# A change to a kernel

A Trainium2 kernel in raw Bass. Each change is traced through the code before it is run; then its result is given, and at the end why.

## The inputs

From the reference program:

~~~python
kernel_name = 'mk_dlrm_tower_d1_rec_r8_107fd1'
~~~

The reference program's inputs, by name, type and shape:

~~~text
dense_ctx: float32 [2048, 16]
ids: int32 [2048, 39]
tbl_0: float32 [125000, 64]
tbl_1: float32 [1250, 64]
tbl_2: float32 [1000, 64]
tbl_3: float32 [1000, 64]
tbl_4: float32 [1000, 64]
tbl_5: float32 [1000, 64]
tbl_6: float32 [1250, 64]
tbl_7: float32 [1250, 64]
tbl_8: float32 [1250, 64]
tbl_9: float32 [1000, 64]
tbl_10: float32 [1000, 64]
tbl_11: float32 [1250, 64]
tbl_12: float32 [1000, 64]
tbl_13: float32 [125000, 64]
tbl_14: float32 [12500, 64]
tbl_15: float32 [1250, 64]
tbl_16: float32 [1250, 64]
tbl_17: float32 [12500, 64]
tbl_18: float32 [125000, 64]
tbl_19: float32 [1000, 64]
tbl_20: float32 [1250, 64]
tbl_21: float32 [1000, 64]
tbl_22: float32 [12500, 64]
tbl_23: float32 [12500, 64]
tbl_24: float32 [1250, 64]
tbl_25: float32 [1250, 64]
tbl_26: float32 [1000, 64]
tbl_27: float32 [1250, 64]
tbl_28: float32 [1250, 64]
tbl_29: float32 [1250, 64]
tbl_30: float32 [1250, 64]
tbl_31: float32 [1250, 64]
tbl_32: float32 [12500, 64]
tbl_33: float32 [1250, 64]
tbl_34: float32 [1000, 64]
tbl_35: float32 [1250, 64]
tbl_36: float32 [1000, 64]
tbl_37: float32 [12500, 64]
tbl_38: float32 [12500, 64]
W_top1: float32 [144, 512]
b_top1: float32 [512]
W_top2: float32 [512, 256]
b_top2: float32 [256]
W_top3: float32 [256, 1]
L0_rec_inner_w: float32 [128, 39]
~~~

## The kernel

This version passes the check below.

~~~python
from contextlib import ExitStack
import concourse.bass as bass
import numpy as np
from concourse import mybir
F32 = mybir.dt.float32
BF16 = mybir.dt.bfloat16
F16 = mybir.dt.float16
F32R = mybir.dt.float32r
I32 = mybir.dt.int32
ALU = mybir.AluOpType
ACT = mybir.ActivationFunctionType
AX = mybir.AxisListType
P = 128
B, F, E, U = 2048, 39, 64, 128
D, H1, H2 = 16, 512, 256
TB = 128
NB = 2 * TB
STEPS = B // NB
KP = 125
PAIR_CH = [8] * 6 + [10] * 3
PAIRS = len(PAIR_CH)
N_ONEHOT = 2 * PAIRS
MAX_CH = max(PAIR_CH)
PARTS = 3
J = 3
EG = 22
PITCH = J * EG
KT = J * F
G = 4
UNITS = -(-EG // G)
SIZE = [min(G, EG - G * u) for u in range(UNITS)]
SIDES = 2
STEP_UNITS = SIDES * UNITS
ORDER = [(u, (j,)) for u in range(UNITS - 1) for j in range(J)] + [(UNITS - 1, (0, 1))]
QUADS = len(ORDER) // 2
LAST_QUAD = [max(n for n, o in enumerate(ORDER) if o[0] == u) // 2 for u in range(UNITS)]
XR = 3
XS = 3
MOVES = 3
SQ = 2
SUMS = QUADS // 2
SUM_E = E // SUMS
OHR = 3
STAGES = 4
DUP = 2
IDR = 3
JOBS = [
    ("look", (0, 0), -0.9), ("look", (0, 1), -0.5), ("look", (1, 0), 1.4), ("look", (1, 1), 1.9),
    ("mlp", 0, 3), ("look", (2, 0), 3.8), ("look", (2, 1), 4.3), ("look", (3, 0), 6), ("look", (3, 1), 6.5),
    ("mlp", 1, 7.2), ("look", (4, 0), 8.4), ("look", (4, 1), 8.9), ("mlp", 2, 10), ("look", (5, 0), 10.6),
    ("look", (5, 1), 11.1), ("mlp", 3, 11.8), ("look", (6, 0), 12.8), ("look", (6, 1), 13.3),
    ("look", (7, 0), 15), ("look", (7, 1), 15.5), ("look", (8, 0), 17.2), ("look", (8, 1), 17.7),
]
assert len(JOBS) % 2 == 0
LEAD = 5.2
START = -4
WIDE = (slice(0, 112), slice(112, KP))
HALF = EG // SIDES
PAIR_AT = [[HALF * h + HALF * n / len(ORDER) for n in range(len(ORDER))] for h in range(SIDES)]
TURN_AT = [[max(PAIR_AT[h][3 * u] - LEAD, HALF * h + 0.3 * u - 3.6) for u in range(UNITS)] for h in range(SIDES)]
TURN_LAG = 0.2
HIGH_LAG = -0.1
LOW_LAG = 0.5
STACK_LAG = 0.6
IDX_AT = 1.5
DENSE_AT = 12
DENSE_HIGH_LAG = 1.5
DENSE_LOW_LAG = 2
QUAD_AT = [[PAIR_AT[h][2 * q + 1] + 0.4 for q in range(QUADS)] for h in range(SIDES)]
SQUARE_LAG = 0.1
ADD_LAG = 0.6
JOB_LAG = 0.4
FILL_LAG = 0.6
READ_LAG = -0.2
HOT_LEAD = 2.7
HOT_AT = [at - HOT_LEAD for kind, what, at in JOBS if kind == "look" and what[1] == 0]
IDS_LAG = 0.4
IDS_AT = [HOT_AT[k - IDR] + IDS_LAG if k >= IDR else HOT_AT[k - IDR + PAIRS] - EG + IDS_LAG for k in range(PAIRS)]
def mlp_jobs(s):
    for n, (kind, part, at) in enumerate(JOBS):
        if kind == "mlp":
            yield n, max(at, EG - 0.6) if part >= 2 and isinstance(s, int) and s == STEPS - 1 else at
def last_in_ring(n, ring, slot):
    return max(m for m in range(n) if m % ring == slot)
def timetable(rows, s):
    steps = [(at + k * EG, k, name, n) for k in (-1, 0, 1) for at, name, n in rows(s + k)
             if START <= at + k * EG < START + EG]
    return [step[1:] for step in sorted(steps, key=lambda step: step[0])]
LOOKS = 2 * PAIRS
MLP_READS = [2, 4, 6, 7]
MLPS = MLP_READS[-1]
def build(nc, tables, ids, ids_by_field, dense_t, w_t, w1, b1, w2, b2, w3, out):
    with ExitStack() as ctx:
        def sb(name, shape, dt):
            return ctx.enter_context(nc.sbuf_tensor(name, shape, dt))
        def pb(name, shape, dt):
            return ctx.enter_context(nc.psum_tensor(name, shape, dt))
        def sem(name):
            return ctx.enter_context(nc.semaphore(name))
        x_all = sb("x_all", [P, 4, F * PITCH], F32)
        x = [x_all[:, k, :] for k in range(4)]
        x_slots = [t.rearrange("p (f c) -> p f c", c=PITCH) for t in x]
        stage = [x_all[0:KP, 2:4, :].rearrange("p k c -> p (k c)")[:, k * 2 * MAX_CH * E:][:, 0:2 * ch * E]
                 .rearrange("p (q c e) -> p q c e", q=2, c=ch)
                 for k, ch in [(n % STAGES, ch) for n, ch in enumerate(PAIR_CH)]]
        idx = [sb(f"idx{k}", [P, F], I32) for k in range(4)]
        idh = [sb(f"idh{k}", [KP, DUP, 2, NB], F16) for k in range(IDR)]
        onehot = [sb(f"onehot{k}", [KP, MAX_CH, 2, NB], BF16) for k in range(OHR)]
        table = [sb(f"table{k}", [KP, 2, ch, PARTS, E], BF16) for k, ch in enumerate(PAIR_CH)]
        row_no = {ch: sb(f"row_no{ch}", [KP, ch], F32) for ch in sorted(set(PAIR_CH))}
        xh = sb("xh", [KT, XR, TB * G], F32R)
        xl = sb("xl", [KT, XR, TB * G], F32R)
        xs = [sb(f"xs{k}", [3 * F, J, TB * G], F32R) for k in range(XS)]
        ws = sb("ws", [3 * F, U], F32R)
        ident = sb("ident", [P, P], F32)
        sq = [sb(f"sq{k}", [P, TB, SUM_E], F32) for k in range(SQ)]
        ids_all = sq[0][0:PAIRS * STEPS, 0:2 * NB // SUM_E, :].rearrange("p b e -> p (b e)").bitcast(I32)
        ids_low = sq[1][0:PAIRS * STEPS, 0:DUP * NB // SUM_E, :].rearrange("p b e -> p (b e)").bitcast(F16).rearrange("p (d c) -> p d c", d=DUP)
        z_part = sb("z_part", [P, TB, SUMS], F32)
        z = [sb(f"z{k}", [P, NB], F32) for k in range(2)]
        dense = sb("dense", [P, NB], F32R)
        dense_f = sb("dense_f", [P, NB], F32)
        y = [sb(f"y{k}", [1, NB], F32) for k in range(2)]
        w1z = sb("w1z", [P, H1], F32)
        w1d = sb("w1d", [P, H1], F32R)
        w2s = sb("w2s", [P, H1 // P, H2], F32)
        w3s = sb("w3s", [P, H2 // P], F32)
        b1s = sb("b1s", [P, H1 // P], F32)
        b2s = sb("b2s", [P, H2 // P], F32)
        h1 = sb("h1", [P, H1 // P, NB], F32)
        w1d_f = h1[0:D, 0:2, :].rearrange("p k c -> p (k c)")
        h2 = sb("h2", [P, H2 // P, NB], F32)
        w3t = h2[0:3 * F, 0, 0:U]
        wl3 = h2[0:3 * F, 0, U:2 * U].bitcast(F32R)
        ones = h2[:, 1, 0:P]
        delta = [pb(f"delta{k}", [P, 4 * NB], F32) for k in range(2)]
        turned = [pb(f"turned{k}", [P, TB * G], F32) for k in range(2)]
        side = [pb(f"side{k}", [P, 512], F32) for k in range(2)]
        idx_in = [sem(f"idx_in{k}") for k in range(4)]
        gathered = [sem(f"gathered{k}") for k in range(4)]
        ids_in = sem("ids_in")
        ids_cast = sem("ids_cast")
        ids_out = sem("ids_out")
        idh_in = [sem(f"idh_in{k}") for k in range(IDR)]
        tables_in = [sem(f"tables_in{k}") for k in range(PAIRS)]
        wj_in = sem("wj_in")
        mlp_in = sem("mlp_in")
        rest_in = sem("rest_in")
        stored = [sem(f"stored{k}") for k in range(2)]
        pads_zero = sem("pads_zero")
        ones_set = sem("ones_set")
        dense_zero = sem("dense_zero")
        ident_set = sem("ident_set")
        rows_set = sem("rows_set")
        part1 = sem("part1")
        rest1 = sem("rest1")
        part2 = sem("part2")
        split = sem("split")
        hot = sem("hot")
        looked = sem("looked")
        filled = sem("filled")
        turned_up = sem("turned_up")
        xh_ready = sem("xh_ready")
        xl_ready = sem("xl_ready")
        dense_in = sem("dense_in")
        w1d_high = sem("w1d_high")
        w1d_low = sem("w1d_low")
        dense_high = sem("dense_high")
        dense_low = sem("dense_low")
        stacked = [sem(f"stacked{k}") for k in range(XS)]
        w_high = sem("w_high")
        w_low = sem("w_low")
        w_ready = sem("w_ready")
        projected = sem("projected")
        squared = sem("squared")
        summed = sem("summed")
        z_ready = sem("z_ready")
        mlp_done = sem("mlp_done")
        mlp_read = sem("mlp_read")
        out_row = out.rearrange("b o -> o b")
        ids16 = nc.dram_tensor("ids16", (PAIRS * STEPS, DUP * 2 * NB), F16).ap()
        at_units = lambda s, h: s * STEP_UNITS + h * UNITS
        at_quads = lambda s, h: s * (SIDES * QUADS) + h * QUADS
        at_sums = lambda s, h: s * (SIDES * SUMS) + h * SUMS
        at_looks = lambda s: (s + 1) * LOOKS
        at_pairs = lambda s: (s + 1) * PAIRS
        at_mlps = lambda s: (s - 1) * 4
        at_reads = lambda s: (s - 1) * MLPS
        def at_stack(s, i):
            return (s * (STEP_UNITS // XS) + i // XS + 1) * (16 * MOVES)
        def before(s, i, ring):
            return (s, i - ring) if i >= ring else (s - 1, i - ring + STEP_UNITS)
        def in_range(s, first=0, last=STEPS - 1):
            return not isinstance(s, int) or first <= s <= last
        def wait(eng, semaphore, value):
            if not isinstance(value, int) or value > 0:
                eng.wait_ge(semaphore, value)
        def supersteps(eng, step, first, last):
            assert (last - first) % 2 == 1
            with eng.Fori(0, (last - first + 1) // 2) as i:
                for k in range(2):
                    step(i * 2 + (first + k), (first + k) % 2)
        with nc.Block() as block:
            @block.sync
            def _(sp):
                def load_idx(s, k):
                    sp.dma_start(idx[k][:, :], ids[bass.ds((s * 2 + k % 2) * TB, TB), :]).then_inc(idx_in[k], 16)
                def load_ids(s, k):
                    if s > 0 or k >= IDR:
                        sp.wait_ge(hot, s * PAIRS + k - IDR + 1)
                    for rows in WIDE:
                        sp.dma_start(idh[k % IDR][rows, :, :, :].rearrange("p d q b -> p (d q b)"),
                                     ids16[k * STEPS + s, :].partition_broadcast(rows.stop - rows.start)
                                     ).then_inc(idh_in[k % IDR], 16)
                def load_table(k):
                    if k >= STAGES:
                        sp.wait_ge(split, k - STAGES + 1)
                    for q in range(2):
                        for rows in WIDE:
                            sp.dma_start(stage[k][rows, q, :, :], tables[2 * k + q].rearrange("(p c) e -> p c e", c=PAIR_CH[k])[rows, :, :]).then_inc(tables_in[k], 16)
                load_idx(0, 0)
                sp.dma_start(ids_all, ids_by_field).then_inc(ids_in, 16)
                load_idx(0, 1)
                load_table(0)
                load_table(1)
                sp.wait_ge(ids_out, 16)
                load_ids(0, 0)
                load_ids(0, 1)
                load_table(2)
                load_ids(0, 2)
                load_table(3)
                sp.dma_start(w1d_f[:, :], w1[P:P + D, :]).then_inc(mlp_in, 16)
                for c in range(3):
                    sp.dma_start(w3t[c:3 * F:3, :], w_t).then_inc(wj_in, 16)
                for k in range(STAGES, PAIRS):
                    load_ids(0, k - 1)
                    load_table(k)
                load_ids(0, PAIRS - 1)
                sp.wait_ge(w_low, 1)
                sp.wait_ge(w_high, 1)
                sp.dma_start(ws[2:3 * F:3, :].bitcast(F32), wl3[2:3 * F:3, :].bitcast(F32)).then_inc(w_ready, 16)
                load_idx(1, 2)
                load_idx(1, 3)
                sp.dma_start(w1z[:, :], w1[0:P, :]).then_inc(rest_in, 16)
                sp.dma_start(w2s[:, :, :], w2.rearrange("(k p) n -> p k n", p=P)).then_inc(rest_in, 16)
                with nc.allow_non_contiguous_dma(reason="small vectors, once"):
                    sp.dma_start(w3s[:, :], w3.rearrange("(k p) o -> p (k o)", p=P)).then_inc(rest_in, 16)
                    sp.dma_start(b1s[:, :], b1.rearrange("(k p) -> p k", p=P)).then_inc(stored[0], 16)
                    sp.dma_start(b2s[:, :], b2.rearrange("(k p) -> p k", p=P)).then_inc(stored[1], 16)
                def restack(s, i):
                    then, last = before(s, i, XS)
                    if not isinstance(then, int) or then >= 0:
                        sp.wait_ge(projected, at_quads(then, last // UNITS) + LAST_QUAD[last % UNITS] + 1)
                    to = xs[i % XS]
                    size = SIZE[i % UNITS]
                    for ready, half, copies in ((xh_ready, xh, (0, 2)), (xl_ready, xl, (1,))):
                        sp.wait_ge(ready, s * STEP_UNITS + i + 1)
                        for c in copies:
                            sp.dma_start(to[c:3 * F:3, :, 0:size * TB].bitcast(F32), half[:, i % XR, 0:size * TB].bitcast(F32)).then_inc(stacked[i % XS], 16)
                def load_dense(s):
                    if s == 0:
                        sp.wait_ge(dense_zero, 2)
                    else:
                        sp.wait_ge(dense_low, s)
                    for r in range(0, P, 32):
                        sp.dma_start(dense_f[r:r + D, :], dense_t[:, s * NB:(s + 1) * NB]).then_inc(dense_in, 16)
                def load_both_idx(s):
                    p = s % 2
                    for k in (2 * p, 2 * p + 1):
                        sp.wait_ge(gathered[k], (s - p) * (8 * (F - N_ONEHOT)))
                        load_idx(s, k)
                def rows(s):
                    todo = []
                    if in_range(s):
                        todo += [(TURN_AT[h][u] + STACK_LAG, "restack", h * UNITS + u) for h in range(SIDES) for u in range(UNITS)]
                        todo += [(DENSE_AT, "load dense", 0)]
                    if in_range(s, last=STEPS - 2):
                        todo += [(IDS_AT[k], "load ids", k) for k in range(PAIRS)]
                    if in_range(s, last=STEPS - 3):
                        todo += [(IDX_AT, "load idx", 0)]
                    return todo
                for s in range(-1, STEPS):
                    for k, name, n in timetable(rows, s):
                        if name == "restack":
                            restack(s + k, n)
                        elif name == "load ids":
                            load_ids(s + k + 1, n)
                        elif name == "load dense":
                            load_dense(s + k)
                        else:
                            load_both_idx(s + k + 2)
                for k in range(2):
                    sp.wait_ge(stored[k], 16 + 16 * (STEPS // 2))
            @block.gpsimd
            def _(pool):
                def gather(s, p, first=False):
                    for k in (2 * p, 2 * p + 1):
                        if not first:
                            pool.wait_ge(turned_up, at_units(s - 2, k % 2) + UNITS)
                        pool.wait_ge(idx_in[k], 16 if first else s * 8 + (16 - 8 * p))
                        if not first:
                            pool.nop(nofuse=True)
                        for f in range(N_ONEHOT, F):
                            pool.indirect_dma_start(
                                x_slots[k][:, f, 0:E], None, tables[f],
                                bass.IndirectOffsetOnAxis(idx[k][:, f:f + 1], 0),
                            ).then_inc(gathered[k], 16)
                for ch, rows in row_no.items():
                    pool.iota(rows[:, :], [[1, ch]], base=0, channel_multiplier=ch,
                              allow_small_or_imprecise_dtypes=True).then_inc(rows_set, 1)
                pool.wait_ge(ones_set, 1)
                pool.affine_select(ident[:, :], ones[:, :], [[-1, P]], ALU.is_equal, 0.0,
                                   base=0, channel_multiplier=1).then_inc(ident_set, 1)
                gather(0, 0, first=True)
                pool.wait_ge(split, PAIRS)
                gather(1, 1, first=True)
                supersteps(pool, gather, 2, STEPS - 1)
            @block.tensor
            def _(pe):
                def free_bank(s, n):
                    known = isinstance(s, int)
                    for back in range(3):
                        for m in reversed(range(n if back == 0 else len(JOBS))):
                            kind, what = JOBS[m][:2]
                            there = not known or (s - back >= 1 if kind == "mlp" else -1 <= s - back < STEPS - 1)
                            if m % 2 == n % 2 and there:
                                if kind == "look":
                                    pe.wait_ge(filled, at_looks(s - back) + 2 * what[0] + what[1] + 1)
                                else:
                                    pe.wait_ge(mlp_read, at_reads(s - back) + MLP_READS[what])
                                return
                def look_up(s, n, k, h):
                    free_bank(s, n)
                    if h == 0:
                        pe.wait_ge(hot, at_pairs(s) + k + 1)
                    if isinstance(s, int) and s == -1 and h == 0:
                        pe.wait_ge(split, k + 1)
                    for q in range(2):
                        for c in range(PAIR_CH[k]):
                            mm = pe.matmul(side[n % 2][:, q * PARTS * E:(q + 1) * PARTS * E],
                                           onehot[k % OHR][:, c, q, h * TB:(h + 1) * TB],
                                           table[k][:, q, c, :, :].rearrange("p r e -> p (r e)"),
                                           start=c == 0, stop=c == PAIR_CH[k] - 1)
                    mm.then_inc(looked, 1)
                def mlp(s, n, part, p):
                    if part == 0:
                        pe.wait_ge(z_ready, s * SIDES)
                        pe.wait_ge(dense_low, s)
                    free_bank(s, n)
                    bank = side[n % 2]
                    if part < 2:
                        for m in range(2):
                            cols = slice((2 * part + m) * P, (2 * part + m + 1) * P)
                            o = bank[:, m * NB:(m + 1) * NB]
                            pe.matmul(o, w1z[:, cols], z[1 - p][:, :], start=True, stop=False)
                            mm = pe.matmul(o, w1d[:, cols], dense[:, :],
                                           start=False, stop=True)
                    elif part == 2:
                        for m in range(2):
                            for k in range(H1 // P):
                                if m == 0:
                                    pe.wait_ge(mlp_read, at_reads(s) + k + 1)
                                mm = pe.matmul(bank[:, m * NB:(m + 1) * NB], w2s[:, k, m * P:(m + 1) * P],
                                               h1[:, k, :], start=k == 0, stop=k == H1 // P - 1)
                    else:
                        for k in range(H2 // P):
                            pe.wait_ge(mlp_read, at_reads(s) + MLP_READS[1] + k + 1)
                            mm = pe.matmul(bank[0:1, 0:NB], w3s[:, k:k + 1], h2[:, k, :],
                                           start=k == 0, stop=k == H2 // P - 1)
                    mm.then_inc(mlp_done, 1)
                def transpose(s, h, u, p):
                    if u == 0:
                        k = 2 * p + h
                        pe.wait_ge(gathered[k], (s - p + 2) * (8 * (F - N_ONEHOT)))
                        pe.wait_ge(filled, at_looks(s) - (1 - h))
                    wait(pe, xl_ready, at_units(s, h) + u - 1)
                    rows = turned[u % 2][0:KT, 0:SIZE[u] * TB].rearrange("p (b g) -> p b g", g=SIZE[u])
                    for g in range(SIZE[u]):
                        e0 = G * u + g
                        mm = pe.transpose(rows[:, :, g], x[2 * p + h][:, e0:e0 + EG * (KT - 1) + 1:EG], ident[:, :])
                    mm.then_inc(turned_up, 1)
                def project(s, h, n):
                    u, js = ORDER[n]
                    i = h * UNITS + u
                    if js[0] == 0:
                        pe.wait_ge(stacked[i % XS], at_stack(s, i))
                    quad = n // 2
                    if n % 2 == 0:
                        wait(pe, squared, at_quads(s, h) + quad - 1)
                    size = SIZE[u]
                    bank = delta[quad % 2][:, (n % 2) * 2 * NB:(n % 2 + 1) * 2 * NB].rearrange("p (b g) -> p b g", g=G)
                    for m, j in enumerate(js):
                        mm = pe.matmul(bank[:, :, m * size:(m + 1) * size], ws[:, :],
                                       xs[i % XS][:, j, 0:size * TB].rearrange("p (b g) -> p b g", g=size), start=True, stop=True)
                    if n % 2 == 1:
                        mm.then_inc(projected, 1)
                def rows(s):
                    todo = []
                    if in_range(s):
                        for h in range(SIDES):
                            todo += [(TURN_AT[h][u] + TURN_LAG, "transpose", (h, u)) for u in range(UNITS)]
                            todo += [(PAIR_AT[h][n], "project", (h, n)) for n in range(len(ORDER))]
                    if in_range(s, last=STEPS - 2):
                        todo += [(at + JOB_LAG, "look up", n) for n, (kind, _, at) in enumerate(JOBS) if kind == "look"]
                    if in_range(s, first=1, last=STEPS):
                        todo += [(at + JOB_LAG, "mlp", n) for n, at in mlp_jobs(s)]
                    return todo
                def step(s, p):
                    for k, name, n in timetable(rows, s):
                        if name == "transpose":
                            transpose(s + k, *n, (p + k) % 2)
                        elif name == "project":
                            project(s + k, *n)
                        elif name == "look up":
                            look_up(s + k, n, *JOBS[n][1])
                        else:
                            mlp(s + k, n, JOBS[n][1], (p + k) % 2)
                pe.wait_ge(ident_set, 1)
                for n, (kind, what, _) in enumerate(JOBS):
                    if kind == "look":
                        look_up(-1, n, *what)
                pe.wait_ge(pads_zero, 2)
                pe.wait_ge(w_ready, 16)
                step(-1, 1)
                step(0, 0)
                pe.wait_ge(pads_zero, 4)
                pe.wait_ge(w1d_low, 2)
                pe.wait_ge(rest_in, 16 * 3)
                supersteps(pe, step, 1, STEPS - 2)
                step(STEPS - 1, 1)
                step(STEPS, 0)
            @block.scalar
            def _(act):
                def high_half(s, h, u):
                    act.wait_ge(turned_up, at_units(s, h) + u + 1)
                    i = h * UNITS + u
                    then, last = before(s, i, XR)
                    if not isinstance(then, int) or then >= 0:
                        act.wait_ge(stacked[last % XS], at_stack(then, last))
                    act.activation(xh[:, i % XR, 0:SIZE[u] * TB], turned[u % 2][0:KT, 0:SIZE[u] * TB], ACT.Copy).then_inc(xh_ready, 1)
                def dense_half(s):
                    act.wait_ge(dense_in, (s + 1) * (16 * P // 32))
                    if not isinstance(s, int) or s > 0:
                        act.wait_ge(mlp_done, at_mlps(s) + 2)
                    act.activation(dense[:, :], dense_f[:, :], ACT.Copy).then_inc(dense_high, 1)
                def square(s, h, quad):
                    act.wait_ge(projected, at_quads(s, h) + quad + 1)
                    part = quad // 2
                    if quad % 2 == 0:
                        wait(act, summed, at_sums(s, h) + part - (SQ - 1))
                    first = (quad % 2) * (SUM_E // 2)
                    act.activation(sq[part % SQ][:, :, first:first + SUM_E // 2].rearrange("p b (k g) -> p k b g", g=G),
                                   delta[quad % 2][:, :].rearrange("p (k b g) -> p k b g", b=TB, g=G), ACT.Square).then_inc(squared, 1)
                def read_mlp(s, n, part, p):
                    act.wait_ge(mlp_done, at_mlps(s) + part + 1)
                    bank = side[n % 2]
                    if part < 3:
                        to, bias = ((h1, b1s), (h1, b1s), (h2, b2s))[part]
                        for m in range(2):
                            k = 2 * part + m if part < 2 else m
                            act.activation(to[:, k, :], bank[:, m * NB:(m + 1) * NB], ACT.Relu,
                                           bias=bias[:, k:k + 1]).then_inc(mlp_read, 1)
                    else:
                        act.wait_ge(stored[1 - p], s * 8 + 8 * p)
                        act.activation(y[1 - p][:, :], bank[0:1, 0:NB], ACT.Copy).then_inc(mlp_read, 1)
                        act.wait_ge(mlp_read, at_reads(s) + MLPS)
                        act.dma_start(out_row[:, bass.ds((s - 1) * NB, NB)], y[1 - p][:, :]).then_inc(stored[1 - p], 16)
                def rows(s):
                    todo = []
                    if in_range(s):
                        for h in range(SIDES):
                            todo += [(TURN_AT[h][u] + HIGH_LAG, "high half", (h, u)) for u in range(UNITS)]
                            todo += [(QUAD_AT[h][q] + SQUARE_LAG, "square", (h, q)) for q in range(QUADS)]
                        todo += [(DENSE_AT + DENSE_HIGH_LAG, "dense high", 0)]
                    if in_range(s, first=1, last=STEPS):
                        todo += [(at + JOB_LAG + READ_LAG, "read mlp", n) for n, at in mlp_jobs(s)]
                    return todo
                def step(s, p):
                    for k, name, n in timetable(rows, s):
                        if name == "high half":
                            high_half(s + k, *n)
                        elif name == "square":
                            square(s + k, *n)
                        elif name == "dense high":
                            dense_half(s + k)
                        else:
                            read_mlp(s + k, n, JOBS[n][1], (p + k) % 2)
                act.wait_ge(ids_in, 16)
                act.activation(ids_low[:, 0, :], ids_all, ACT.Copy).then_inc(ids_cast, 1)
                act.wait_ge(ids_cast, 2)
                act.dma_start(ids16, ids_low.rearrange("p d c -> p (d c)")).then_inc(ids_out, 16)
                for k in range(PAIRS + 1):
                    if k < PAIRS:
                        act.wait_ge(tables_in[k], 2 * 16 * len(WIDE))
                        act.activation(table[k][:, :, :, 0, :], stage[k], ACT.Copy).then_inc(part1, 1)
                    if k:
                        act.wait_ge(rest1, k)
                        act.activation(table[k - 1][:, :, :, 1, :], stage[k - 1], ACT.Copy).then_inc(part2, 1)
                    if k == STAGES - 1:
                        act.wait_ge(wj_in, 16 * 3)
                        act.activation(ws[:, :], w3t[:, :], ACT.Copy).then_inc(w_high, 1)
                        act.wait_ge(mlp_in, 16)
                        act.wait_ge(dense_zero, 2)
                        act.activation(w1d[0:D, :], w1d_f[:, :], ACT.Copy).then_inc(w1d_high, 1)
                        act.activation(w1d[64:64 + D, :], w1d_f[:, :], ACT.Copy).then_inc(w1d_high, 1)
                act.wait_ge(w1d_low, 1)
                act.activation(w1d[96:96 + D, :], w1d[32:32 + D, :].bitcast(F32), ACT.Copy).then_inc(w1d_low, 1)
                step(-1, 1)
                step(0, 0)
                for k in range(2):
                    act.wait_ge(stored[k], 16)
                supersteps(act, step, 1, STEPS - 2)
                step(STEPS - 1, 1)
                step(STEPS, 0)
            @block.vector
            def _(dve):
                def make_hot(s, k):
                    dve.wait_ge(idh_in[k % IDR], ((s + 1) * (PAIRS // IDR) + k // IDR + 1) * (16 * len(WIDE)))
                    if k >= OHR:
                        dve.wait_ge(looked, at_looks(s) + 2 * (k - OHR) + 2)
                    elif not (isinstance(s, int) and s == -1):
                        dve.wait_ge(looked, at_looks(s - 1) + 2 * last_in_ring(PAIRS, OHR, k) + 2)
                    ch = PAIR_CH[k]
                    for c in range(0, ch, DUP):
                        ins = dve.tensor_scalar(onehot[k % OHR][:, c:c + DUP, :, :], idh[k % IDR][:, :, :, :],
                                                row_no[ch][:, c:c + 1], None, ALU.is_equal)
                    ins.then_inc(hot, 1)
                def low_half(s, h, u):
                    dve.wait_ge(xh_ready, at_units(s, h) + u + 1)
                    i = h * UNITS + u
                    dve.tensor_tensor(xl[:, i % XR, 0:SIZE[u] * TB], turned[u % 2][0:KT, 0:SIZE[u] * TB],
                                      xh[:, i % XR, 0:SIZE[u] * TB].bitcast(F32), ALU.subtract).then_inc(xl_ready, 1)
                def dense_rest(s):
                    dve.wait_ge(dense_high, s + 1)
                    dve.tensor_tensor(dense[P // 2:P, :], dense_f[P // 2:P, :], dense[P // 2:P, :].bitcast(F32),
                                      ALU.subtract).then_inc(dense_low, 1)
                def fill(s, n, k, h, p):
                    dve.wait_ge(looked, at_looks(s) + 2 * k + h + 1)
                    parts = side[n % 2][:, 0:2 * PARTS * E].rearrange("p (q r e) -> p q e r", q=2, r=PARTS)
                    dve.tensor_reduce(x_slots[2 * p + h][:, 2 * k:2 * k + 2, 0:E], parts, AX.X, ALU.add).then_inc(filled, 1)
                def add(s, h, part, p):
                    dve.wait_ge(squared, at_quads(s, h) + 2 * part + 2)
                    if part == 0:
                        wait(dve, z_ready, s * SIDES + h)
                    dve.tensor_reduce(z_part[:, :, part], sq[part % SQ][:, :, :], AX.X, ALU.add).then_inc(summed, 1)
                    if part == SUMS - 1:
                        dve.wait_ge(summed, at_sums(s, h) + SUMS)
                        dve.tensor_reduce(z[p][:, h * TB:(h + 1) * TB], z_part[:, :, :], AX.X, ALU.add).then_inc(z_ready, 1)
                def rows(s):
                    todo = []
                    if in_range(s):
                        for h in range(SIDES):
                            todo += [(TURN_AT[h][u] + LOW_LAG, "low half", (h, u)) for u in range(UNITS)]
                            todo += [(QUAD_AT[h][2 * m + 1] + ADD_LAG, "add", (h, m)) for m in range(SUMS)]
                        todo += [(DENSE_AT + DENSE_LOW_LAG, "dense low", 0)]
                    if in_range(s, last=STEPS - 2):
                        todo += [(at + FILL_LAG, "fill", n) for n, (kind, _, at) in enumerate(JOBS) if kind == "look"]
                        todo += [(HOT_AT[k], "make hot", k) for k in range(PAIRS)]
                    return todo
                def step(s, p):
                    for k, name, n in timetable(rows, s):
                        if name == "low half":
                            low_half(s + k, *n)
                        elif name == "add":
                            add(s + k, *n, (p + k) % 2)
                        elif name == "fill":
                            fill(s + k, n, *JOBS[n][1], (p + k + 1) % 2)
                        elif name == "dense low":
                            dense_rest(s + k)
                        else:
                            make_hot(s + k, n)
                dve.memset(ones[:, :], 1.0).then_inc(ones_set, 1)
                dve.wait_ge(ids_in, 16)
                dve.tensor_scalar(ids_low[:, 1, :], ids_all, 1.0, None, ALU.subtract).then_inc(ids_cast, 1)
                for t in x_slots[0:2]:
                    dve.memset(t[:, :, E:PITCH], 0.0).then_inc(pads_zero, 1)
                dve.memset(w1d[:, :].bitcast(F32), 0.0).then_inc(dense_zero, 1)
                dve.memset(dense_f[:, :], 0.0).then_inc(dense_zero, 1)
                dve.wait_ge(rows_set, len(row_no))
                make_hot(-1, 0)
                make_hot(-1, 1)
                def fill_first(pair):
                    for n, (kind, what, _) in enumerate(JOBS):
                        if kind == "look" and what[0] == pair:
                            fill(-1, n, *what, 0)
                for k in range(PAIRS + 1):
                    if k < PAIRS:
                        dve.wait_ge(part1, k + 1)
                        dve.tensor_tensor(stage[k], stage[k], table[k][:, :, :, 0, :], ALU.subtract).then_inc(rest1, 1)
                    if k:
                        dve.wait_ge(part2, k)
                        dve.tensor_tensor(table[k - 1][:, :, :, 2, :], stage[k - 1], table[k - 1][:, :, :, 1, :],
                                          ALU.subtract).then_inc(split, 1)
                    if k == PAIRS - 2:
                        dve.wait_ge(w_high, 1)
                        dve.tensor_tensor(wl3[:, :], w3t[:, :], ws[:, :].bitcast(F32), ALU.subtract).then_inc(w_low, 1)
                        dve.wait_ge(w1d_high, 2)
                        dve.tensor_tensor(w1d[32:32 + D, :], w1d_f[:, :], w1d[0:D, :].bitcast(F32), ALU.subtract).then_inc(w1d_low, 1)
                    if k >= 2:
                        fill_first(k - 2)
                        if k < PAIRS:
                            make_hot(-1, k)
                fill_first(PAIRS - 1)
                dve.wait_ge(split, PAIRS)
                for t in x_slots[2:4]:
                    dve.memset(t[:, :, E:PITCH], 0.0).then_inc(pads_zero, 1)
                step(-1, 1)
                step(0, 0)
                supersteps(dve, step, 1, STEPS - 2)
                step(STEPS - 1, 1)
                step(STEPS, 0)
def kernel(**inputs):
    import concourse.bacc as bacc
    from concourse.bass_utils import run_bass_kernel_spmd as run
    nc = bacc.Bacc("TRN2", target_bir_lowering=False, num_devices=1)
    arrays = {}
    def put(name, a):
        a = np.ascontiguousarray(a)
        arrays[name] = a
        return nc.dram_tensor(name, a.shape, mybir.dt.from_np(a.dtype), kind="ExternalInput").ap()
    small = []
    for ch in PAIR_CH:
        small += [f for f in range(F) if inputs[f"tbl_{f}"].shape[0] == KP * ch and f not in small][:2]
    slots = small + [f for f in range(F) if f not in small]
    ids = np.asarray(inputs["ids"])
    tables = [put(f"tbl_{f}", inputs[f"tbl_{f}"]) for f in slots]
    args = [
        put("ids", ids[:, slots]),
        put("ids_by_field", ids[:, small].reshape(STEPS, NB, PAIRS, 2).transpose(2, 0, 3, 1).reshape(PAIRS * STEPS, 2 * NB)),
        put("dense_t", np.asarray(inputs["dense_ctx"]).T),
        put("w_t", np.asarray(inputs["L0_rec_inner_w"])[:, slots].T),
    ]
    args += [put(n, inputs[n]) for n in ("W_top1", "b_top1", "W_top2", "b_top2", "W_top3")]
    out = nc.dram_tensor("out", (B, 1), F32, kind="ExternalOutput").ap()
    build(nc, tables, *args, out)
    r = run(nc, [arrays], core_ids=[0])
    return r.results[0]["out"]
~~~

## The check

Each version is built for the chip and then run in the instruction-level simulator with its race detector on. The run must end, and the outputs must be finite and agree with the reference within bounds. A version can fail by a data race, a semaphore race, a deadlock, NaN or inf, wrong values, a read of memory that it has not written, or a refusal by the build. The simulator fills memory that was never written with NaN and refuses most reads of bytes that still belong to an earlier tile.

## Change 1, to the kernel above

~~~diff
--- before.py
+++ after.py
@@ -74,7 +74,7 @@
 READ_LAG = -0.2
 HOT_LEAD = 2.7
 HOT_AT = [at - HOT_LEAD for kind, what, at in JOBS if kind == "look" and what[1] == 0]
-IDS_LAG = 0.4
+IDS_LAG = 1.4
 IDS_AT = [HOT_AT[k - IDR] + IDS_LAG if k >= IDR else HOT_AT[k - IDR + PAIRS] - EG + IDS_LAG for k in range(PAIRS)]
 def mlp_jobs(s):
     for n, (kind, part, at) in enumerate(JOBS):
@@ -206,8 +206,8 @@
                 def load_idx(s, k):
                     sp.dma_start(idx[k][:, :], ids[bass.ds((s * 2 + k % 2) * TB, TB), :]).then_inc(idx_in[k], 16)
                 def load_ids(s, k):
-                    if s > 0 or k >= IDR:
-                        sp.wait_ge(hot, s * PAIRS + k - IDR + 1)
+                    if k >= IDR:
+                        sp.wait_ge(hot, k - IDR + 1)
                     for rows in WIDE:
                         sp.dma_start(idh[k % IDR][rows, :, :, :].rearrange("p d q b -> p (d q b)"),
                                      ids16[k * STEPS + s, :].partition_broadcast(rows.stop - rows.start)
@@ -274,8 +274,6 @@
                     if in_range(s):
                         todo += [(TURN_AT[h][u] + STACK_LAG, "restack", h * UNITS + u) for h in range(SIDES) for u in range(UNITS)]
                         todo += [(DENSE_AT, "load dense", 0)]
-                    if in_range(s, last=STEPS - 2):
-                        todo += [(IDS_AT[k], "load ids", k) for k in range(PAIRS)]
                     if in_range(s, last=STEPS - 3):
                         todo += [(IDX_AT, "load idx", 0)]
                     return todo
@@ -283,8 +281,6 @@
                     for k, name, n in timetable(rows, s):
                         if name == "restack":
                             restack(s + k, n)
-                        elif name == "load ids":
-                            load_ids(s + k + 1, n)
                         elif name == "load dense":
                             load_dense(s + k)
                         else:
@@ -443,6 +439,12 @@
                     if not isinstance(s, int) or s > 0:
                         act.wait_ge(mlp_done, at_mlps(s) + 2)
                     act.activation(dense[:, :], dense_f[:, :], ACT.Copy).then_inc(dense_high, 1)
+                def load_ids(s, k):
+                    act.wait_ge(hot, s * PAIRS + k - IDR + 1)
+                    for rows in WIDE:
+                        act.dma_start(idh[k % IDR][rows, :, :, :].rearrange("p d q b -> p (d q b)"),
+                                      ids16[bass.ds(k * STEPS + s, 1), :].rearrange("o n -> (o n)").partition_broadcast(rows.stop - rows.start)
+                                      ).then_inc(idh_in[k % IDR], 16)
                 def square(s, h, quad):
                     act.wait_ge(projected, at_quads(s, h) + quad + 1)
                     part = quad // 2
@@ -472,6 +474,8 @@
                             todo += [(TURN_AT[h][u] + HIGH_LAG, "high half", (h, u)) for u in range(UNITS)]
                             todo += [(QUAD_AT[h][q] + SQUARE_LAG, "square", (h, q)) for q in range(QUADS)]
                         todo += [(DENSE_AT + DENSE_HIGH_LAG, "dense high", 0)]
+                    if in_range(s, last=STEPS - 2):
+                        todo += [(IDS_AT[k], "load ids", k) for k in range(PAIRS)]
                     if in_range(s, first=1, last=STEPS):
                         todo += [(at + JOB_LAG + READ_LAG, "read mlp", n) for n, at in mlp_jobs(s)]
                     return todo
@@ -483,6 +487,8 @@
                             square(s + k, *n)
                         elif name == "dense high":
                             dense_half(s + k)
+                        elif name == "load ids":
+                            load_ids(s + k + 1, n)
                         else:
                             read_mlp(s + k, n, JOBS[n][1], (p + k) % 2)
                 act.wait_ge(ids_in, 16)
~~~

### Trace

1. Hunks in order.
- `IDS_LAG` 0.4 → 1.4: every `IDS_AT[k]` moves later by 1.
- SP `load_ids`: waits only for `k >= IDR`, on `hot >= k - IDR + 1`; touches `idh`, `idh_in`, `ids16`.
- SP `rows` and its loop: "load ids" row and branch removed, with the `hot` wait for s ≥ 1.
- ACT gains `load_ids(s, k)`: waits `hot`, two DMAs from `ids16[bass.ds(k * STEPS + s, 1), :]` to `idh[k % IDR]`, 16 each on `idh_in[k % IDR]`.
- ACT `rows` and `step`: "load ids" row, call `load_ids(s + k + 1, n)`.

2. SP prologue. Every remaining call has s = 0, where old and new conditions and values coincide. `rows` inside the new ACT function is a local loop name; the outer `rows` is untouched.

3. Times. Look times with h = 0: -0.9, 1.4, 3.8, 6, 8.4, 10.6, 12.8, 15, 17.2. `HOT_AT` = -3.6, -1.3, 1.1, 3.3, 5.7, 7.9, 10.1, 12.3, 14.5. `IDS_AT[0..2]` = 10.1, 12.3, 14.5 minus 22 plus 1.4 = -10.5, -8.3, -6.1; `IDS_AT[3..8]` = -2.2, 0.1, 2.5, 4.7, 7.1, 9.3. The window is [-4, 18), so k = 0..2 of `rows(s+1)` run in `step(s)` at 11.5, 13.7, 15.9 as `load_ids(s+2, k)`; k = 3..8 run in `step(s)` as `load_ids(s+1, k)`.

4. Loop bounds: does the symbolic loop issue loads past the table? `supersteps(act, step, 1, 6)` covers s = 1..6, where `in_range` is always true. At s = 6, offset +1 gives `load_ids(8, 0..2)`. On SP, s was an int and `rows(7)` with `last=STEPS - 2` dropped these. The extra loads are new. DVE `make_hot` has all `HOT_AT` inside the window at offset 0, so it has no matching extra: `make_hot(6, k)` is the last set.

5. Waits of the extra loads: `hot >= 72 + k - 2` = 70, 71, 72. `hot` totals 9 (prologue) + 7·9 (s = 0..6) = 72. All three are met, by `make_hot(6, 6..8)` at 10.1, 12.3, 14.5, ahead of 11.5, 13.7, 15.9. No hang here.

6. Addresses of the extra loads: row `k * 8 + 8` = 8, 16, 24, of 72 rows. All are in bounds and written by `act.dma_start(ids16, ids_low...)`. The largest real row is 8·8 + 7 = 71. The extra data lands in `idh[0..2]` after their last readers, `make_hot(6, 6..8)`, which the waits of step 5 cover; no `make_hot` follows.

7. Extra increments: can they meet a wait early? The last DVE wait on `idh_in[0]` is (7·3 + 2 + 1)·32 = 768 in `make_hot(6, 6)`. The extra DMA is issued only after that `make_hot` raises `hot` to 70, so 768 was already passed; the counts end at 800. Their completion is never awaited, but ACT still runs all of `step(7)` and `step(8)`, and nothing touches `idh` again. The Trainium skill does not say how an unawaited DMA at the end is treated.

8. Regular counts. `step(-1)`: `load_ids(1, 0..2)` waits `hot` 7, 8, 9, raised by the prologue's `make_hot(-1, 6..8)`, which need `part2` from ACT's prologue, already issued. `make_hot(0, 0)` waits (3 + 1)·32 = 128: SP loads k = 0, 3, 6 give 96, ACT adds 32. SP's load of k = 6 completed before `make_hot(-1, 6)`, so the two queues never have loads of one slot in flight together. Middle trip: `load_ids(4, 4)` waits 36 + 2 = 38, raised by `make_hot(3, 1)`, the previous reader of `idh[1]`. Both DMAs of a load are awaited together as 32, which matters since the Trainium skill, DMA: Bandwidth & Descriptors, states only the full count means landed data.

9. `ids16` order. It is written by ACT's own DMA, and the same page states one queue does not order two DMAs. ACT never waits `ids_out`. The chain: `sp.wait_ge(ids_out, 16)` → SP loads → `idh_in` → `make_hot` → `hot` → `act.wait_ge(hot, ...)` with value ≥ 7. That orders the read transitively.

10. Deadlock from ACT blocking on `hot`? Each load sits 1.4 after the `make_hot` it awaits. That `make_hot(s, j)` needs its ids, loaded at `HOT_AT[j-3] + 1.4`, about 5.5 earlier, and `looked` for pair j-3. Example j = 3 at 3.3: load at -2.2, look (0,1) on PE at -0.1. DVE work ahead of it depends on ACT work timed earlier still: low half lags high half by 0.6, add lags square by 0.5. PE work ahead of those looks waits on `mlp_read` and `squared` of earlier times. `read mlp` precedes its PE job by 0.2 only: part 1, ACT 7.4, after load k = 7 at 7.1, which needs `make_hot` at 5.7, hence look (1,1) at 2.3. Every edge points back by more than 0.2, so no cycle forms.

11. Operand legality. ACT already issues a DMA with a `bass.ds` offset inside the loop (`out_row[...]`); here the dynamic row is flattened and partition-broadcast, f16 to f16, no cast, so HWDGE serves it. `s * PAIRS + ...` is a register expression like `at_pairs`. Builder limits on registers are not printed.

12. Weighing. Counts, slot reuse and ordering close. The riskiest new accesses are the `ids16` read and the overwrite of `idh`, both closed by `act.wait_ge(hot, s * PAIRS + k - IDR + 1)`. The three stray loads stay in bounds. Residual risks are a build refusal of the dynamic broadcast or the unawaited DMAs. The forecast is a pass.

Verdict before the run: it passes the check (chance of passing: 74 in 100).

### Result

The version failed with a semaphore race.

~~~text
SemaphoreRace: The program ends on core 0 but no engine of the core is ordered after these semaphore increments. Wait for each on core 0 before the program ends (a plain Pool drain also waits for Pool's own DMAs):
  semaphore $111 idh_in0: Activation (I-4331) (incremented it to 784), Activation (I-4332) (incremented it to 800)
  semaphore $112 idh_in1: Activation (I-4380) (incremented it to 784), Activation (I-4381) (incremented it to 800)
  semaphore $113 idh_in2: Activation (I-4401) (incremented it to 784), Activation (I-4402) (incremented it to 800)
~~~

## Trying a fix

Step 7 already found it: the message's increments to 784 and 800 on `idh_in0`, `idh_in1` and `idh_in2` are the two DMAs of `load_ids(8, 0)`, `load_ids(8, 1)` and `load_ids(8, 2)`. A wait for 800 on each semaphore is missing before the program ends.

~~~diff
--- before.py
+++ after.py
@@ -519,4 +519,6 @@
                 step(STEPS - 1, 1)
                 step(STEPS, 0)
+                for k in range(IDR):
+                    act.wait_ge(idh_in[k], (STEPS * (PAIRS // IDR) + 1) * (16 * len(WIDE)))
             @block.vector
             def _(dve):
~~~

Each slot gets 24 real loads and one stray load, and (8 * 3 + 1) * 32 = 800 is the whole count, so ACT ends ordered after every increment. The value is reached without another engine, so no deadlock is added. All of ACT's other work precedes the wait. The main remaining risk is a second fault behind this message; it looks small, since the counts and the reuse of `idh` were traced as closed. Chance of passing: 93 in 100.

The patched version passed the check.

The run confirms that waiting for 800 on each `idh_in` slot closes the race; the patched version was not run on a chip. The patch cures the fault and keeps the whole change, but also the six useless DMAs. "The value is reached without another engine" is false: 96 of each slot's 800 come from SP's prologue loads, although these have landed by the time ACT waits.

## Why change 1 failed

The message gives the rule: before the program ends, some engine must be ordered after every DMA's semaphore increment. In the kernel before the change, SP issued "load ids" from a Python loop with an int `s`, so `last=STEPS - 2` dropped `rows(7)` and each count ended at 768, which `make_hot` awaits. What a DMA still in flight at the end does on a chip was not run.

The trace in hindsight. Steps 4 to 6 found the three stray loads, and step 7 counted the semaphores to 800 correctly. Step 7 then let them go: "Their completion is never awaited, but ACT still runs all of `step(7)` and `step(8)`, and nothing touches `idh` again." ACT's later work in `step(7)` and `step(8)` does not cover the completion of these DMAs, and step 9 itself relied on a semaphore wait, `sp.wait_ge(ids_out, 16)`, to know a DMA complete. Step 7 asked whether the increments could meet a wait early; that no wait follows them it noted and let go.

The printed code showed the gap: the highest wait on `idh_in` is 768 against a final 800, whereas the closing `sp.wait_ge(stored[k], 16 + 16 * (STEPS // 2))` exists to await the last stores. Step 12's "Counts, slot reuse and ordering close" is false of the `idh_in` counts. It listed the unawaited DMAs as a residual risk, although they are issued on every schedule and no wait follows them.

Step 10's "Every edge points back by more than 0.2" is false too. ACT's "read mlp" is timed 0.2 before the PE job whose `mlp_done` it awaits, and "high half" is timed 0.3 before the transpose whose `turned_up` it awaits, so those edges point forward. The absence of a deadlock is borne out by the patched version, which passed with the same row times, not by that line.

To carry over. When a DMA row moves from a Python loop into a symbolic loop whose range guard passes every non-int index, run the last trip at every timetable offset and compare each DMA semaphore's final count with its highest wait; a count above the last wait is a fault even if the data is never read, unless something else orders an engine after those increments, as the message says a plain Pool drain does for Pool's own DMAs.
